# A change to a kernel

A Trainium2 kernel in raw Bass. Each change is traced through the code before it is run; then its result is given, and at the end why.

## The inputs

The reference program's inputs, by name, type and shape:

~~~text
L0_attn_x: float32 [2, 1024, 128]
L0_attn_ln1_w: float32 [128]
L0_attn_ln2_w: float32 [128]
L0_attn_time_decay: float32 [128]
L0_attn_time_first: float32 [128]
L0_attn_time_mix_k: float32 [128]
L0_attn_time_mix_v: float32 [128]
L0_attn_time_mix_r: float32 [128]
L0_attn_W_key: float32 [128, 128]
L0_attn_W_value: float32 [128, 128]
L0_attn_W_recept: float32 [128, 128]
L0_attn_W_out: float32 [128, 128]
L0_attn_time_mix_k2: float32 [128]
L0_attn_time_mix_r2: float32 [128]
L0_attn_W_key2: float32 [128, 512]
L0_attn_W_value2: float32 [512, 128]
L0_attn_W_recept2: float32 [128, 128]
L0_ffn_wg: float32 [128, 8]
L0_ffn_w1: float32 [8, 128, 512]
L0_ffn_b1: float32 [8, 512]
L0_ffn_w2: float32 [8, 512, 128]
L0_ffn_b2: float32 [8, 128]
L1_attn_qk_w: float32 [128, 128]
L1_attn_qk_b: float32 [128]
L1_attn_v_w: float32 [128, 128]
L1_attn_v_b: float32 [128]
L1_attn_hash_a: float32 [10]
L1_ffn_Wg: float32 [8, 128, 512]
L1_ffn_Wu: float32 [8, 128, 512]
L1_ffn_Wd: float32 [8, 512, 128]
~~~

## The kernel

This version passes the check below. Parts that the changes do not touch are left out, as marked.

~~~python
import math
from contextlib import ExitStack
import concourse.bass as bass
from concourse import mybir
ALU = mybir.AluOpType
ACT = mybir.ActivationFunctionType
AX = mybir.AxisListType
F32 = mybir.dt.float32
F16 = mybir.dt.float16
F32R = mybir.dt.float32r
P = 128
B, T, C = 2, 1024, 128
N = B * T
NT = N // P
CH = 512
NC = N // CH
TPC = CH // P
CPB = T // CH
E = 8
H = 512
HC = H // P
TOPK = 2
CAP = TOPK * N // E
HEADS = 16
DH = C // HEADS
HPG = 4
HG = HEADS // HPG
NG = B * HG
GT = T // P
AUG = P // HPG
HASH = DH + 2
U_HASH = 0.75
MASK = 10000.0
SAFE_SCORE = 60.0
RMS_EPS = 1e-6
LN_EPS = 1e-5
WKV_EPS = 1e-8
CLIP = 20.0
W_SCALE = 256.0
LN1, LN2, DECAY, FIRST, MIXK, MIXV, MIXR, MIXK2, MIXR2, B1 = range(10)
NCOLS = B1 + E * HC
class Shared:
    pass
def schedule(chunks, order):
    return [(s - p, p) for s in range(chunks + len(order) - 1) for p in order if 0 <= s - p < chunks]
def chain(eng, sem, count=None):
    count = [0] if count is None else count
    def link(ins):
        count[0] += 1
        ins.then_inc(sem, 1)
        eng.wait_ge(sem, count[0])
    return link
def shifted(buf, c):
    b, o = c // CPB, 1 + (c % CPB) * CH
    return buf[:, b, o:o + CH], buf[:, b, o - 1:o - 1 + CH]
def scale_raw(nc, pool, g, e):
    if e < E:
        pool.wait_ge(g.raw0_in[e // 2], 64)
        nc.gpsimd.tensor_scalar(g.raw0[:, e, :], g.raw0[:, e, :], W_SCALE, 1.0, ALU.mult, ALU.mult).then_inc(g.raw0_scaled, 1)
    if e >= 1:
        pool.wait_ge(g.w0h_ready, e)
        nc.gpsimd.tensor_tensor(g.w0l[:, e - 1, :], g.raw0[:, e - 1, :], g.w0h[:, e - 1, :], ALU.subtract)
def high_part(nc, act, g, e):
    act.wait_ge(g.raw0_scaled, e + 1)
    nc.scalar.activation(g.w0h[:, e, :], g.raw0[:, e, :], ACT.Copy).then_inc(g.w0h_ready, 1)
def time_mix(nc, g, a):
    with ExitStack() as ctx:
        def sb(name, shape, dt=F32):
            return ctx.enter_context(nc.sbuf_tensor(name, shape, dt))
        def sem(name):
            return ctx.enter_context(nc.semaphore(name))
# ... lines 72 to 90 left out
        pb = g.pb
        tr_bank = lambda c: pb[:, c % 2, :]
        k_ps, v_ps, r_ps = pb[:, 2, :], pb[:, 3, :], pb[:, 4, :]
        out_bank = lambda c: pb[:, 5 + c % 2, :]
        x_in = [sem(f"x_in{c}") for c in range(NC)]
        rows_in = sem("rows_in")
# ... lines 97 to 122 left out
            def load_x(c):
                sp.dma_start(g.x0[:, c * TPC:(c + 1) * TPC, :], a.x_tiles[:, c * TPC:(c + 1) * TPC, :]).then_inc(x_in[c], 16)
# ... lines 125 to 193 left out
        def _(dve):
# ... lines 195 to 198 left out
            for c, phase in plan:
                h, sh = shifted(hT, c)
                if phase == 0:
# ... lines 202 to 204 left out
                    if c == 0:
# ... lines 206 to 208 left out
                        link(nc.vector.tensor_scalar(ew[:, 3:4], ew[:, 0:1], -1.0, -CLIP, ALU.mult, ALU.max))
                        nc.vector.tensor_scalar(ew[:, 1:2], ew[:, 3:4], CLIP, None, ALU.min).then_inc(wclip_ready, 1)
                if phase == 2:
                    dve.wait_ge(hT_ready, c + 1)
# ... lines 213 to 286 left out
def channel_mix(nc, g, a):
    with ExitStack() as ctx:
        def sb(name, shape, dt=F32):
            return ctx.enter_context(nc.sbuf_tensor(name, shape, dt))
        def sem(name):
            return ctx.enter_context(nc.semaphore(name))
# ... lines 293 to 311 left out
        pb = g.pb
        tr_bank = lambda c: pb[:, c % 2, :]
        key_bank = lambda n: pb[:, 2 + n % 2, :]
        r_ps = pb[:, 4, :]
        val_bank = lambda c: pb[:, 5 + c % 2, :]
        w_in = sem("cm_w_in")
        ss_ready = sem("cm_ss_ready")
# ... lines 319 to 340 left out
        def _(sp):
            sp.dma_start(w_k[:, :], a.W_key2).then_inc(w_in, 16)
            sp.dma_start(w_v[:, :, :], a.W_value2.rearrange("(k p) c -> p k c", p=P)).then_inc(w_in, 16)
            sp.dma_start(w_r[:, :], a.W_recept2).then_inc(w_in, 16)
        @block.gpsimd
        def _(pool):
            for c, phase in plan:
                if phase == 0:
                    t = slice(c * TPC, (c + 1) * TPC)
                    pool.wait_ge(ms_ready, c + 1)
                    nc.gpsimd.tensor_tensor(rstd[:, t], ms[:, t], g.minus_half[:, 0:TPC], ALU.pow).then_inc(rstd_ready, 1)
                    scale_raw(nc, pool, g, NC + c)
                if phase == 4:
                    pool.wait_ge(vare_ready, c + 1)
                    nc.gpsimd.tensor_tensor(rs[:, c % 2, :], vare[:, c % 2, :], g.minus_half[:, 0:TPC], ALU.pow).then_inc(rs_ready, 1)
            scale_raw(nc, pool, g, E)
# ... lines 357 to 382 left out
        def _(dve):
# ... lines 384 to 386 left out
            for c, phase in plan:
# ... lines 388 to 392 left out
                if phase == 1:
# ... lines 394 to 396 left out
                    for i in range(TPC):
                        t = c * TPC + i
                        last = nc.vector.tensor_scalar(hx[:, c % 2, i, :], g.x1[:, t, :], rstd[:, t:t + 1], None, ALU.mult)
                    last.then_inc(hx_ready, 1)
                if phase == 2:
# ... lines 402 to 417 left out
                if phase == 4:
# ... lines 419 to 433 left out
                    if c >= 2:
                        dve.wait_ge(rs_ready, c - 1)
                    nc.vector.tensor_scalar(vare[:, c % 2, :], mv[:, c % 2, :, 1], LN_EPS, None, ALU.add).then_inc(vare_ready, 1)
                if phase == 5:
                    dve.wait_ge(rs_ready, c + 1)
# ... lines 439 to 478 left out
def route(nc, g, a):
    with ExitStack() as ctx:
        def sb(name, shape, dt=F32):
            return ctx.enter_context(nc.sbuf_tensor(name, shape, dt))
        def sem(name):
            return ctx.enter_context(nc.semaphore(name))
# ... lines 485 to 504 left out
        pb = g.pb
        tr_bank = lambda c: pb[:, c % 2, :]
        logit_ps = pb[:, 2, 0:NT * E].rearrange("p (t e) -> p t e", e=E)
        within_ps = pb[:, 3, 0:E * TOPK * NT]
        total_ps = pb[:, 3, 256:256 + E * TOPK * NT]
        bias_bank = lambda c: pb[:, 4 + c % 2, :]
        w_in = sem("ro_w_in")
        turned = sem("ro_turned")
# ... lines 513 to 529 left out
        def _(sp):
            sp.dma_start(w_g[:, :], a.wg).then_inc(w_in, 16)
            sp.dma_start(b2[:, :], a.b2).then_inc(w_in, 16)
        @block.gpsimd
        def _(pool):
            nc.gpsimd.memset(upper[:, :], 1.0).then_inc(consts_ready, 1)
            nc.gpsimd.memset(ones[:, :], 1.0).then_inc(consts_ready, 1)
            nc.gpsimd.memset(resets[:, :, :], 1.0).then_inc(consts_ready, 1)
            nc.gpsimd.iota(rank[:, :, :], pattern=[[0, NT], [-1, E]], base=E, channel_multiplier=0,
                           allow_small_or_imprecise_dtypes=True).then_inc(consts_ready, 1)
            pool.wait_ge(consts_ready, 4)
            nc.gpsimd.affine_select(out=upper[:, :], in_=upper[:, :], compare_op=ALU.is_ge, fill=0.0,
                                    base=0, pattern=[[1, P]], channel_multiplier=-1).then_inc(consts_ready, 1)
            nc.gpsimd.memset(resets[:, :, 0:1], 0.0).then_inc(consts_ready, 1)
        @block.scalar
        def _(act):
            for c in range(NC):
                cols = slice(c * CH, (c + 1) * CH)
                act.wait_ge(turned, c + 1)
                nc.scalar.activation(xT[:, cols], tr_bank(c), ACT.Copy).then_inc(xT_ready, 1)
                nc.scalar.activation(g.xh[:, cols], tr_bank(c), ACT.Copy).then_inc(xh_ready, 1)
            act.wait_ge(gap_ready, 1)
            nc.scalar.activation(egap[:, :], gap[:, :], ACT.Exp).then_inc(egap_ready, 1)
            for c in range(NC):
                act.wait_ge(gate_turned, c + 1)
                nc.scalar.activation(gT[:, c * CH:(c + 1) * CH], tr_bank(c)[0:E, :], ACT.Copy).then_inc(gT_ready, 1)
        @block.vector
        def _(dve):
# ... lines 558 to 577 left out
            dve.wait_ge(counts_ready, 1)
            flat = lambda buf: buf[:, :, :, :].rearrange("p e k t -> p (e k t)")
            link(nc.vector.tensor_tensor_scan(flat(upto), resets[:, :, :].rearrange("p e n -> p (e n)"), total_ps, 0.0,
                                              ALU.mult, ALU.add))
# ... lines 582 to 585 left out
            dve.wait_ge(egap_ready, 1)
            link(nc.vector.tensor_scalar(esum[:, :], egap[:, :], 1.0, None, ALU.add))
            link(nc.vector.reciprocal(wk[:, 0, :], esum[:, :]))
            link(nc.vector.tensor_tensor(wk[:, 1, :], egap[:, :], wk[:, 0, :], ALU.mult))
# ... lines 590 to 594 left out
            dve.wait_ge(gate_ready, 1)
            link(nc.vector.tensor_scalar(g.gate_down[:, :, :], g.gate[:, :, :], 1.0 / W_SCALE, None, ALU.mult))
            for c in range(NC):
                cols = slice(c * CH, (c + 1) * CH)
# ... lines 599 to 640 left out
def experts(nc, g, a):
    with ExitStack() as ctx:
        def sb(name, shape, dt=F32):
            return ctx.enter_context(nc.sbuf_tensor(name, shape, dt))
        def sem(name):
            return ctx.enter_context(nc.semaphore(name))
        RING = 4
# ... lines 648 to 651 left out
        pb = g.pb
        hid_bank = lambda n: pb[:, n % RING, :]
        out_bank = lambda c: pb[:, 4 + c % 2, :]
        hid_ready = sem("ex_hid_ready")
        b1_ready = sem("ex_b1_ready")
# ... lines 657 to 661 left out
        def chunks(step, e, final):
            for c in range(NC):
                if c < NC - 1:
                    step(0, e, c + 1)
                elif not final:
                    step(0, e + 1, 0)
                step(1, e, c)
        def every_expert(eng, step):
            step(0, 0, 0)
            with eng.Fori(0, E - 1) as e:
                chunks(step, e, False)
            chunks(step, E - 1, True)
        @block.tensor
        def _(pe):
            def step(layer, e, c):
                q = e * NC + c
                if layer == 0:
                    x = slice(c * CH, (c + 1) * CH)
                    for k in range(HC):
                        pe.wait_ge(hh_ready, q * HC + k + 1)
                        w = slice(k * P, (k + 1) * P)
                        for i, (lhs, rhs) in enumerate(((g.w0h, g.xh), (g.w0h, g.xl), (g.w0l, g.xh))):
                            last = nc.tensor.matmul(hid_bank(k), lhs[:, bass.ds(e, 1), w], rhs[:, x], start=(i == 0), stop=(i == 2))
                        last.then_inc(hid_ready, 1)
                else:
                    pe.wait_ge(hl_ready, q * HC + (RING + HC))
                    pe.wait_ge(out_used, q + 1)
                    for i in range(TPC):
                        tok = slice(i * P, (i + 1) * P)
                        for k in range(HC):
                            w2 = slice(H + k * P, H + (k + 1) * P)
                            for j, (lhs, rhs) in enumerate(((hh, g.w0h), (hh, g.w0l), (hl, g.w0h))):
                                last = nc.tensor.matmul(out_bank(c)[:, tok], lhs[:, c % 2, k, tok], rhs[:, bass.ds(e, 1), w2],
                                                        start=(k == 0 and j == 0), stop=(k == HC - 1 and j == 2))
                    last.then_inc(out_ready, 1)
            pe.sem_inc(out_ready, 2)
# ... lines 698 to 700 left out
            def step(layer, e, c):
                if layer == 0:
                    q = e * NC + c
                    act.wait_ge(b1_ready, e + 1)
                    act.wait_ge(out_ready, q + 1)
                    for k in range(HC):
                        n = q * HC + k
                        b1 = b1_now[:, k:k + 1]
                        act.wait_ge(hid_ready, n + 1)
                        act.wait_ge(hl_ready, n + 1)
                        nc.scalar.activation(h32[:, k, :], hid_bank(k), ACT.Relu, scale=1.0 / W_SCALE, bias=b1)
                        nc.scalar.activation(hh[:, c % 2, k, :], hid_bank(k), ACT.Relu, scale=1.0 / W_SCALE,
                                             bias=b1).then_inc(hh_ready, 1)
# ... lines 714 to 716 left out
        def _(dve):
            def step(layer, e, c):
                q = e * NC + c
                if layer == 0:
                    if c == 0:
                        dve.wait_ge(hh_ready, q * HC + RING)
                        nc.vector.tensor_scalar(b1_now[:, :], g.cols[:, bass.ds(e * HC + B1, HC)], 1.0, None, ALU.mult).then_inc(b1_ready, 1)
                    for k in range(HC):
                        dve.wait_ge(hh_ready, q * HC + (k + 1 + RING))
                        nc.vector.tensor_tensor(hl[:, c % 2, k, :], h32[:, k, :], hh[:, c % 2, k, :], ALU.subtract).then_inc(hl_ready, 1)
                else:
                    dve.wait_ge(out_ready, q + 3)
                    for i in range(TPC):
                        t = c * TPC + i
                        last = nc.vector.scalar_tensor_tensor(
                            out=g.moe[:, t, :], in0=out_bank(c)[:, i * C:(i + 1) * C], scalar=g.gate_down_flat[:, bass.ds(e * NT + t, 1)],
                            in1=g.moe[:, t, :], op0=ALU.mult, op1=ALU.add)
                    last.then_inc(out_used, 1)
# ... lines 735 to 737 left out
def project(nc, g, a, m, ctx):
    stage = Shared()
    def sb(name, shape, dt=F32):
        return ctx.enter_context(nc.sbuf_tensor(name, shape, dt))
    def sem(name):
        return ctx.enter_context(nc.semaphore(name))
    NB = 2 * C + HASH
# ... lines 745 to 770 left out
    pb = g.pb
    tr_bank = lambda c: pb[:, c % 2, :]
    qkv_ps = lambda c: pb[:, 2 + 2 * (c % 2):4 + 2 * (c % 2), :].rearrange("p a n -> p (a n)").rearrange("p (t m) -> p t m", m=2 * C)
    w_in = sem("pj_w_in")
    brow_in = sem("pj_brow_in")
# ... lines 776 to 797 left out
    def of_chunk(buf, c):
        b, t0 = c // CPB, (c % CPB) * TPC
        part = buf[:, b * HG:(b + 1) * HG, t0:t0 + TPC]
        return part.rearrange("p g t h d -> p g (t h) d") if len(buf.shape) == 5 else part.rearrange("p g t h -> p g (t h)")
    def sync(sp):
        sp.dma_start(w_raw[:, 0, :], a.qk_w).then_inc(w_in, 16)
        sp.dma_start(w_raw[:, 1, :], a.v_w).then_inc(w_in, 16)
        for lo, v in ((0, a.qk_b), (C, a.v_b), (2 * C, a.hash_a)):
            sp.dma_start(brow[:, lo:lo + v.shape[0]], v.rearrange("(a n) -> a n", a=1)).then_inc(brow_in, 16)
    def gpsimd(pool):
# ... lines 808 to 811 left out
        for c, phase in late_plan:
# ... lines 813 to 815 left out
            if phase == 3:
                pool.wait_ge(qkv_used, c + 1)
                weights = bcast[:, 2 * C:2 * C + DH].rearrange("p (g n d) -> p g n d", g=1, n=1)
                nc.gpsimd.tensor_tensor(of_chunk(hashed, c), of_chunk(g.q, c), weights.broadcast_to([P, HG, TPC * HPG, DH]),
                                        ALU.mult).then_inc(hashed_ready, 1)
        heads = lambda buf: buf.rearrange("p g h -> p (g h)")
        clear_sides(nc, pool, m)
        pool.wait_ge(mx_ready, 1)
# ... lines 824 to 827 left out
    def scalar(act):
        for c, phase in late_plan:
            if phase == 2:
                act.wait_ge(turned, c + 1)
                if c >= 2:
                    act.wait_ge(qkv_ready, c - 1)
                nc.scalar.activation(xT[:, c % 2, :], tr_bank(c), ACT.Copy).then_inc(xT_ready, 1)
            if phase == 3:
                act.wait_ge(qkv_used, c + 1)
                nc.scalar.activation(of_chunk(squares, c), of_chunk(g.q, c), ACT.Square).then_inc(squares_ready, 1)
    def vector(dve):
        link = chain(dve, dve_step)
        for c, phase in plan:
            rows = slice(c * TPC, (c + 1) * TPC)
            if phase == 0:
# ... lines 843 to 847 left out
                link(last)
                nc.vector.tensor_scalar(vare[:, c % 2, :], mv[:, c % 2, :, 1], LN_EPS, None, ALU.add).then_inc(vare_ready, 1)
            if phase == 1:
                dve.wait_ge(rs_ready, c + 1)
# ... lines 852 to 863 left out
            if phase == 3:
# ... lines 865 to 872 left out
                last.then_inc(qkv_used, 1)
        every = lambda buf: buf[:, :, :, :].rearrange("p g t h -> p (g t h)")
        rowsof = lambda buf: buf[:, :, :, :, :].rearrange("p g t h d -> p (g t h) d")
        per_head = lambda buf: buf.rearrange("p g (o h) -> p g o h", o=1).broadcast_to([P, NG, GT, HPG])
        dve.wait_ge(squares_ready, NC)
        link(nc.vector.tensor_reduce(every(nsq), rowsof(squares), AX.X, ALU.add))
# ... lines 879 to 881 left out
        dve.wait_ge(mxall_ready, 1)
        link(nc.vector.tensor_scalar(sc[:, 0, :, :], mxall[:, :, :], 1e-24, None, ALU.max))
        link(nc.vector.reciprocal(sc[:, 2, :, :], sc[:, 0, :, :]))
        nc.vector.tensor_scalar(sc[:, 1, :, :], sc[:, 2, :, :], U_HASH ** 2, None, ALU.mult).then_inc(s2_ready, 1)
        link(nc.vector.tensor_reduce(longest[:, :], mxall[:, :, :].rearrange("p g h -> p (g h)"), AX.X, ALU.max))
        nc.vector.tensor_scalar(g.large[:, :], longest[:, :], SAFE_SCORE * DH ** 0.5, None, ALU.is_gt).then_inc(m.large_ready, 1)
        link(nc.vector.tensor_scalar(every(hq), every(qa), 0.0, None, ALU.is_ge))
        link(nc.vector.tensor_scalar(every(g.qbit), every(hq), 2.0, -1.0, ALU.mult, ALU.add))
        dve.wait_ge(s2_ready, 1)
        link(nc.vector.tensor_tensor(nsq2[:, :, :, :], nsq[:, :, :, :], per_head(sc[:, 1, :, :]), ALU.mult))
        link(nc.vector.tensor_tensor(every(tmp), every(nsq2), every(nsq2), ALU.mult))
        for i, part in enumerate((nsq2, tmp)):
            link(nc.vector.tensor_scalar(every(part), every(part), -1.0, 0.5, ALU.mult, ALU.add))
            link(nc.vector.tensor_scalar(every(part), every(part), bcast[:, 2 * C + DH + i:2 * C + DH + i + 1], None, ALU.mult))
        link(nc.vector.tensor_tensor(every(tmp), every(tmp), every(nsq2), ALU.add))
        dve.wait_ge(s_ready, 1)
        link(nc.vector.tensor_tensor(pk[:, :, :, :], qa[:, :, :, :], per_head(sc[:, 0, :, :]), ALU.mult))
        link(nc.vector.tensor_tensor(every(pk), every(pk), every(tmp), ALU.add))
        nc.vector.tensor_scalar(every(hk), every(pk), 0.0, None, ALU.is_ge).then_inc(hk_ready, 1)
        dve.wait_ge(hk_ready, 1)
        link(nc.vector.tensor_scalar(every(g.kbit), every(hk), MASK, -MASK / 2, ALU.mult, ALU.add))
# ... lines 903 to 941 left out
def one_group(buf, G):
    if len(buf.shape) == 5:
        return buf[:, bass.ds(G, 1), :, :, :].rearrange("p o t h d -> p (o t h) d")
    return buf[:, bass.ds(G, 1), :, :].rearrange("p o t (h d) -> p (o t h) d", d=1)
def side_rows(buf, lo, n):
    return buf[:, :, :, lo:lo + n].rearrange("p t h d -> p (t h) d")
def clear_sides(nc, pool, m):
    nc.gpsimd.memset(m.qs[:, :, :, :], 0.0).then_inc(m.cleared, 1)
    nc.gpsimd.memset(m.ks[:, :, :, :], 0.0).then_inc(m.cleared, 1)
    nc.gpsimd.memset(m.va[:, :, :, :, :], 0.0).then_inc(m.cleared, 1)
    pool.wait_ge(m.cleared, 3)
    nc.gpsimd.memset(m.qs[:, :, :, 0:1], 1.0).then_inc(m.cleared, 1)
    nc.gpsimd.memset(m.ks[:, :, :, 0:1], -MASK / 2).then_inc(m.cleared, 1)
    nc.gpsimd.memset(m.ks[:, :, :, 2:4], 1.0).then_inc(m.cleared, 1)
    nc.gpsimd.memset(m.va[:, :, :, :, DH:DH + 1], 1.0).then_inc(m.cleared, 1)
def write_sides(nc, dve, g, G, qs, ks, scaled, step, ready, with_lift):
    flat = scaled[:, :, :, :].rearrange("p t h d -> p (t h) d")
    nc.vector.tensor_copy(side_rows(ks, 1, 1), one_group(g.kbit, G))
    nc.vector.tensor_copy(side_rows(qs, 1, 1), one_group(g.qbit, G))
    nc.vector.tensor_scalar(flat, one_group(g.q, G), DH ** -0.5, None, ALU.mult)
    if with_lift:
        nc.vector.tensor_copy(side_rows(qs, 2, 1).bitcast(F32R), one_group(g.lift, G))
# ... lines 964 to 973 left out
def maxima(nc, g, a, m, ctx):
    stage = Shared()
    def sb(name, shape, dt=F32):
        return ctx.enter_context(nc.sbuf_tensor(name, shape, dt))
    def sem(name):
        return ctx.enter_context(nc.semaphore(name))
# ... lines 980 to 982 left out
    pb = g.pb
    place = lambda i: pb[:, 2 * i:2 * i + 2, :].rearrange("p a n -> p (a n)")
    USES = GT * HPG
    step = sem("mx_step")
# ... lines 987 to 992 left out
    def vector(dve):
        dve.wait_ge(m.cleared, 7)
        dve.wait_ge(m.large_ready, 1)
        large = dve.value_load(g.large[0:1, 0:1])
        with dve.If(large > 0):
            with dve.Fori(0, NG) as G:
                write_sides(nc, dve, g, G, qs, ks, scaled, step, sides_ready, False)
                dve.wait_ge(turned, 2 * G + 2)
                nc.vector.tensor_copy(qT, place(2))
                nc.vector.tensor_copy(kT, place(3)).then_inc(taken, 1)
                for t in range(GT):
                    for h in range(HPG):
                        n = t * HPG + h
                        dve.wait_ge(s_ready, G * USES + (n + 1))
                        nc.vector.tensor_reduce(peak[:, t, h:h + 1], place(n % 2), AX.X, ALU.max).then_inc(peak_ready, 1)
                dve.wait_ge(peak_ready, G * USES + USES)
                nc.vector.tensor_scalar(one_group(g.lift, G), peak[:, :, :].rearrange("p t (h d) -> p (t h) d", d=1),
                                        -1.0, None, ALU.mult).then_inc(lift_ready, 1)
                dve.wait_ge(lift_ready, G + 1)
    def tensor(pe):
        pe.wait_ge(m.large_ready, 1)
        large = pe.value_load(g.large[0:1, 0:1])
        with pe.If(large > 0):
            with pe.Fori(0, NG) as G:
                pe.wait_ge(sides_ready, G + 1)
                for i, side in enumerate((qs, ks)):
# ... lines 1019 to 1023 left out
                for t in range(GT):
                    for h in range(HPG):
                        n = t * HPG + h
                        if n >= 2:
                            pe.wait_ge(peak_ready, G * USES + (n - 1))
                        part = slice(h * AUG, (h + 1) * AUG)
                        for half in range(2):
                            cols = slice(half * CH, (half + 1) * CH)
                            last = nc.tensor.matmul(place(n % 2)[:, cols], qT[part, t * P:(t + 1) * P], kT[part, cols],
                                                    start=True, stop=True)
                        last.then_inc(s_ready, 1)
# ... lines 1035 to 1037 left out
def attend(nc, g, a, m, ctx, following):
    stage = Shared()
    def sb(name, shape, dt=F32):
        return ctx.enter_context(nc.sbuf_tensor(name, shape, dt))
    def sem(name):
        return ctx.enter_context(nc.semaphore(name))
# ... lines 1044 to 1047 left out
    pb = g.pb
    ring = lambda pos: pb[:, 2 * (pos % 3):2 * (pos % 3) + 2, :].rearrange("p a n -> p (a n)")
    pv_ps = pb[:, 6:8, :].rearrange("p a n -> p (a n)")
    prep_ready = sem("at_prep_ready")
# ... lines 1052 to 1071 left out
    POS = {kind: pos for pos, (kind, n) in enumerate(uses) if kind != "S"}
    LEN = 36
    def place_free(eng, G, pos, first, last):
        back = pos - 3
        if back < 0:
# ... lines 1077 to 1079 left out
            G = G - 1
# ... lines 1081 to 1083 left out
        if kind == "S":
            eng.wait_ge(exp_done, G * (GT * HPG) + (n + 1))
        if kind == "O" and not first:
            eng.wait_ge(o_ready, G)
        if kind == "Q" and not last:
            eng.wait_ge(qT_ready, G + 2)
        if kind == "Q" and last:
            eng.wait_ge(following.xh_ready, 1)
        if kind == "K" and not last:
            eng.wait_ge(kT_ready, G + 2)
    def take_out(dve, G, turned_ps):
        out = turned_ps.rearrange("p (t h r) -> p t h r", t=GT, h=HPG)
        dve.wait_ge(o_turned, G + 1)
        nc.vector.reciprocal(rden[:, :, :].rearrange("p t (h o) -> p t h o", o=1), out[:, :, :, DH:DH + 1]).then_inc(rden_ready, 1)
        dve.wait_ge(rden_ready, G + 1)
        rows = lambda buf: buf.rearrange("p t h d -> p (t h) d")
        nc.vector.tensor_tensor(
            g.ctx[:, bass.ds(G, 1), :, :, :].rearrange("p o t h d -> p (o t h) d"),
            rows(out[:, :, :, 0:DH]),
            rden[:, :, :].rearrange("p t (h o) -> p (t h) o", o=1).broadcast_to([P, GT * HPG, DH]), ALU.mult).then_inc(o_ready, 1)
    def turn_out(pe, G, to):
        pe.wait_ge(oT_ready, G + 1)
        for t in range(GT):
            last = nc.tensor.transpose(to[:, t * P:(t + 1) * P], oT[:, t * P:(t + 1) * P], g.ident[:, :])
        last.then_inc(o_turned, 1)
    def groups(eng, group):
        group(0, 0, True, False)
        with eng.Fori(0, (NG - 2) // 2) as i:
            group(2 * i + 1, 1, False, False)
            group(2 * i + 2, 0, False, False)
        group(NG - 1, 1, False, True)
    def sync(sp):
        for e in range(E):
            if e >= 2:
                sp.wait_ge(raw1_used, e - 1)
            for i, src in enumerate((a.Wg[e], a.Wu[e])):
                sp.dma_start(raw1[:, e % 2, i * H:(i + 1) * H], src).then_inc(raw1_in[e % 2], 16)
            sp.dma_start(raw1[:, e % 2, 2 * H:3 * H].rearrange("p (k c) -> p k c", k=HC),
                         a.Wd[e].rearrange("(k p) c -> p k c", p=P)).then_inc(raw1_in[e % 2], 16)
    def scalar(act):
        def group(G, par, first, last):
            for pos, (kind, n) in enumerate(uses):
                if kind == "S":
                    kt = n // HPG
                    act.wait_ge(s_ready, G * (GT * HPG) + (n + 1))
                    if n % HPG == 0 and not (first and kt < 2):
                        act.wait_ge(pv_done, G * GT + (kt - 1))
                    nc.scalar.activation(ex[:, kt % 2, n % HPG, :], ring(pos), ACT.Exp).then_inc(exp_done, 1)
                if kind == "Q" and last:
                    following.take_x(act, 0, ring(pos)[:, 0:CH])
        groups(act, group)
    def vector(dve):
        def prepare(G, par, first):
            if not first:
                dve.wait_ge(k_turned, G)
            nc.vector.tensor_copy(va[:, par, :, :, 0:DH].rearrange("p t h d -> p (t h) d"), one_group(g.v, G))
            write_sides(nc, dve, g, G, qs, ks, scaled, prep_step, prep_ready, True)
        def take_sides(G, par):
            dve.wait_ge(q_turned, G + 1)
            nc.vector.tensor_copy(qT[:, par, :], ring(POS["Q"])).then_inc(qT_ready, 1)
            dve.wait_ge(k_turned, G + 1)
            nc.vector.tensor_copy(kT[:, par, :], ring(POS["K"])).then_inc(kT_ready, 1)
        def take_pv(G):
            dve.wait_ge(pv_done, (G + 1) * GT)
            nc.vector.tensor_copy(oT[:, :], pv_ps).then_inc(oT_ready, 1)
        def split(G, par):
            raw = raw1[:, par, :]
            high, low = (buf[:, bass.ds(G, 1), :].rearrange("p o n -> p (o n)") for buf in (g.w1h, g.w1l))
            dve.wait_ge(raw1_in[par], (G - par) * 24 + 48)
            nc.vector.tensor_scalar(high, raw, W_SCALE, None, ALU.mult).then_inc(high_ready, 1)
            dve.wait_ge(high_ready, G + 1)
            nc.vector.scalar_tensor_tensor(out=low, in0=raw, scalar=W_SCALE, in1=high, op0=ALU.mult,
                                           op1=ALU.subtract).then_inc(raw1_used, 1)
        def group(G, par, first, last):
            if not first:
                take_pv(G - 1)
                take_out(dve, G - 1, ring(POS["O"]))
            if not last:
                prepare(G + 1, 1 - par, False)
                take_sides(G + 1, 1 - par)
            split(G, par)
            if last:
                following.norm_in_stats(dve, 0)
                following.norm_in(dve, 0)
                following.norm_in_stats(dve, 1)
                following.low_x(dve, 0)
        prepare(0, 0, True)
        take_sides(0, 0)
        groups(dve, group)
        take_pv(NG - 1)
    def last_out(dve):
        take_out(dve, NG - 1, pv_ps)
    def tensor(pe):
        def warm(count):
            for _ in range(count):
                nc.tensor.matmul(pv_ps[:, 0:CH], g.ident[:, :], g.x0[:, 0:TPC, :].rearrange("p t c -> p (t c)"), start=True, stop=True)
        def turn(src, kind, done):
            for t in range(GT):
                last = nc.tensor.transpose(ring(POS[kind])[:, t * P:(t + 1) * P],
                                           src[:, t, :, :].rearrange("p h r -> p (h r)"), g.ident[:, :])
            last.then_inc(done, 1)
        def values(G, par, kt, half, first):
            if half == 0:
                pe.wait_ge(exp_done, G * (GT * HPG) + (kt + 1) * HPG)
                if kt == 0 and not first:
                    pe.wait_ge(oT_ready, G)
            for h in range(HPG):
                cols = slice(half * CH, (half + 1) * CH)
                last = nc.tensor.matmul(pv_ps[h * AUG:(h + 1) * AUG, cols], va[:, par, kt, h, :], ex[:, kt % 2, h, cols],
                                        start=(kt == 0), stop=(kt == GT - 1))
            if half == 1:
                last.then_inc(pv_done, 1)
        def group(G, par, first, last_group):
            pe.wait_ge(kT_ready, G + 1)
            pe.wait_ge(qT_ready, G + 1)
            for pos, (kind, n) in enumerate(uses):
                if kind == "S":
                    kt, h = n // HPG, n % HPG
                    place_free(pe, G, pos, first, last_group)
                    part = slice(h * AUG, (h + 1) * AUG)
                    for half in range(2):
                        cols = slice(half * CH, (half + 1) * CH)
                        last = nc.tensor.matmul(ring(pos)[:, cols], kT[part, par, kt * P:(kt + 1) * P], qT[part, par, cols],
                                                start=True, stop=True)
                    last.then_inc(s_ready, 1)
                    if h in (1, 3):
                        if kt >= 1:
                            values(G, par, kt - 1, h // 2, first)
                        elif not first:
                            values(G - 1, 1 - par, GT - 1, h // 2, False)
                        else:
                            warm(1)
                if kind == "O" and not first:
                    place_free(pe, G, pos, first, last_group)
                    turn_out(pe, G - 1, ring(POS["O"]))
                if kind in "QK" and not last_group:
                    place_free(pe, G, pos, first, last_group)
                    if kind == "Q":
                        pe.wait_ge(prep_ready, G + 2)
                    turn(qs if kind == "Q" else ks, kind, q_turned if kind == "Q" else k_turned)
                if kind == "Q" and last_group:
                    place_free(pe, G, pos, first, last_group)
                    following.turn_x(pe, 0, ring(pos)[:, 0:CH])
        warm(3)
        pe.wait_ge(prep_ready, 1)
        turn(qs, "Q", q_turned)
        turn(ks, "K", k_turned)
        warm(1)
        groups(pe, group)
        values(NG - 1, 1, GT - 1, 0, False)
        values(NG - 1, 1, GT - 1, 1, False)
    def turn_last(pe):
        turn_out(pe, NG - 1, pv_ps)
    stage.sync = sync
    stage.scalar = scalar
    stage.last_out = last_out
    stage.turn_last = turn_last
    stage.vector = vector
    stage.tensor = tensor
    return stage
def feed(nc, g, a, m, ctx):
    stage = Shared()
    def sb(name, shape, dt=F32):
        return ctx.enter_context(nc.sbuf_tensor(name, shape, dt))
    def sem(name):
        return ctx.enter_context(nc.semaphore(name))
    LAG = 2
    STEPS = E * HC
    silu, h32, hh, hl, sums = m.silu, m.h32, m.hh, m.hl, m.sums
    eye = sb("fd_eye", [P, P], F16)
    xT, xn, z, y = m.xT, m.xn, m.z, m.y
    stats = sb("fd_stats", [P, TPC, 6])
    mv_in = sb("fd_mv_in", [P, TPC, 2])
    mv_out = sb("fd_mv_out", [P, TPC, 2])
    vare = sb("fd_vare", [P, 2, TPC])
    rs = sb("fd_rs", [P, 2, TPC])
    steps = [0]
    pb = g.pb
    gate_ps = lambda k: pb[:, 2 * (k % 2), :]
    up_ps = lambda k: pb[:, 2 * (k % 2) + 1, :]
    sum_ps = lambda c: pb[:, 4 + c % 2, :]
    turn_ps = pb[:, 6, :]
    eye_ready = sem("fd_eye_ready")
    in_vare_ready = sem("fd_in_vare_ready")
    in_rs_ready = sem("fd_in_rs_ready")
    x_ready = sem("fd_x_ready")
    x_turned = sem("fd_x_turned")
    xT_ready = sem("fd_xT_ready")
    xh_ready = sem("fd_xh_ready")
    xl_ready = sem("fd_xl_ready")
    gate_ready = sem("fd_gate_ready")
    up_ready = sem("fd_up_ready")
    silu_ready = sem("fd_silu_ready")
    h_ready = sem("fd_h_ready")
    hh_ready = sem("fd_hh_ready")
    hl_ready = sem("fd_hl_ready")
    added = sem("fd_added")
    summed = sem("fd_summed")
    sums_ready = sem("fd_sums_ready")
    sums_turned = sem("fd_sums_turned")
    out_vare_ready = sem("fd_out_vare_ready")
    out_rs_ready = sem("fd_out_rs_ready")
    y_ready = sem("fd_y_ready")
    stored = [sem(f"fd_stored{i}") for i in range(2)]
    dve_step = sem("fd_dve_step")
    def whole(eng, step, mid, late):
        for c in range(NC):
            for k in range(HC):
                step(c, 0, k)
            mid(c)
            with eng.Fori(1, E // 2) as e:
                for k in range(HC):
                    step(c, e, k)
            late(c)
            with eng.Fori(E // 2, E) as e:
                for k in range(HC):
                    step(c, e, k)
    def wait(eng, sem, value):
        if not (isinstance(value, int) and value <= 0):
            eng.wait_ge(sem, value)
    def take_x(act, c, ps):
        cols = slice(c * CH, (c + 1) * CH)
        act.wait_ge(x_turned, c + 1)
        if c >= 1:
            act.wait_ge(xl_ready, c)
        nc.scalar.activation(xT[:, :], ps, ACT.Copy).then_inc(xT_ready, 1)
        nc.scalar.activation(g.xh[:, cols], ps, ACT.Copy).then_inc(xh_ready, 1)
    def norm_stats(link, mv, of):
        for i in range(TPC):
            last = nc.vector.bn_stats(stats[:, i, :], of[:, i * C:(i + 1) * C])
        link(last)
        for i in range(TPC):
            last = nc.vector.bn_aggr(mv[:, i, :], stats[:, i, :])
        link(last)
    def norm_in_stats(dve, c):
        link = chain(dve, dve_step, steps)
        b, t0, rows = c // CPB, (c % CPB) * TPC, slice(c * TPC, (c + 1) * TPC)
        zc = z[:, c % 2, :]
        link(nc.vector.tensor_tensor(
            zc.rearrange("p (t g n) -> p t g n", t=TPC, g=HG),
            g.x0[:, rows, :].rearrange("p t (g n) -> p t g n", g=HG),
            g.ctx[:, b * HG:(b + 1) * HG, t0:t0 + TPC, :, :].rearrange("p g t h d -> p t g (h d)"), ALU.add))
        norm_stats(link, mv_in, zc)
        nc.vector.tensor_scalar(vare[:, 0, :], mv_in[:, :, 1], LN_EPS, None, ALU.add).then_inc(in_vare_ready, 1)
    def norm_in(dve, c):
        dve.wait_ge(in_rs_ready, c + 1)
        for i in range(TPC):
            last = nc.vector.tensor_scalar(xn[:, i, :], z[:, c % 2, i * C:(i + 1) * C], mv_in[:, i, 0:1], rs[:, 0, i:i + 1],
                                           ALU.subtract, ALU.mult)
        last.then_inc(x_ready, 1)
    def low_x(dve, c):
        dve.wait_ge(xh_ready, c + 1)
        nc.vector.tensor_tensor(g.xl[:, c * CH:(c + 1) * CH], xT[:, :], g.xh[:, c * CH:(c + 1) * CH],
                                ALU.subtract).then_inc(xl_ready, 1)
    def turn_x(pe, c, ps):
        pe.wait_ge(x_ready, c + 1)
        for i in range(TPC):
            last = nc.tensor.transpose(ps[:, i * P:(i + 1) * P], xn[:, i, :], g.ident[:, :])
        last.then_inc(x_turned, 1)
    def sync(sp):
        for c in range(NC):
            sp.wait_ge(y_ready, c + 1)
            sp.dma_start(a.out_tiles[:, c * TPC:(c + 1) * TPC, :], y[:, c % 2, :, :]).then_inc(stored[c % 2], 16)
        sp.wait_ge(stored[0], 16 * (NC // 2))
        sp.wait_ge(stored[1], 16 * (NC // 2))
    def gpsimd(pool):
        nc.gpsimd.memset(eye[:, :], 0.0).then_inc(eye_ready, 1)
        pool.wait_ge(eye_ready, 1)
        nc.gpsimd.affine_select(out=eye[:, :], in_=eye[:, :], compare_op=ALU.not_equal, fill=W_SCALE,
                                base=0, pattern=[[-1, P]], channel_multiplier=1).then_inc(eye_ready, 1)
        def rsqrt_in(c):
            pool.wait_ge(in_vare_ready, c + 1)
            nc.gpsimd.tensor_tensor(rs[:, 0, :], vare[:, 0, :], g.minus_half[:, 0:TPC], ALU.pow).then_inc(in_rs_ready, 1)
        def rsqrt_out(c):
            pool.wait_ge(out_vare_ready, c + 1)
            nc.gpsimd.tensor_tensor(rs[:, 1, :], vare[:, 1, :], g.minus_half[:, 0:TPC], ALU.pow).then_inc(out_rs_ready, 1)
        rsqrt_in(0)
        rsqrt_in(1)
        for c in range(NC):
            if c >= 1:
                rsqrt_out(c - 1)
            if c < NC - 2:
                rsqrt_in(c + 2)
        rsqrt_out(NC - 1)
    def scalar(act):
        def take_sums(c):
            act.wait_ge(summed, c + 1)
            if c >= 1:
                act.wait_ge(sums_turned, c)
            nc.scalar.activation(sums[:, :], sum_ps(c), ACT.Copy, scale=1.0 / W_SCALE).then_inc(sums_ready, 1)
        def high(n, k):
            act.wait_ge(h_ready, n + 1)
            wait(act, added, n - 2)
            nc.scalar.activation(hh[:, k, :], h32[:, k % 2, :], ACT.Copy).then_inc(hh_ready, 1)
        def step(c, e, k):
            n = c * STEPS + e * HC + k
            act.wait_ge(gate_ready, n + 1)
            wait(act, h_ready, n - 1)
            nc.scalar.activation(silu[:, k % 2, :], gate_ps(k), ACT.Silu, scale=1.0 / W_SCALE).then_inc(silu_ready, 1)
            if not (isinstance(n, int) and n == 0):
                high(n - 1, (k - 1) % HC)
            if c >= 1 and isinstance(e, int) and k == LAG:
                take_sums(c - 1)
        whole(act, step, lambda c: None, lambda c: take_x(act, c + 1, turn_ps) if c < NC - 1 else None)
        high(NC * STEPS - 1, HC - 1)
        take_sums(NC - 1)
    def vector(dve, before):
        link = chain(dve, dve_step, steps)
        def norm_out_stats(c):
            dve.wait_ge(sums_turned, c + 1)
            norm_stats(link, mv_out, sum_ps(c))
            nc.vector.tensor_scalar(vare[:, 1, :], mv_out[:, :, 1], LN_EPS, None, ALU.add).then_inc(out_vare_ready, 1)
        def norm_out(c):
            dve.wait_ge(out_rs_ready, c + 1)
            if c >= 2:
                dve.wait_ge(stored[c % 2], 16)
            for i in range(TPC):
                last = nc.vector.tensor_scalar(y[:, c % 2, i, :], sum_ps(c)[:, i * C:(i + 1) * C], mv_out[:, i, 0:1],
                                               rs[:, 1, i:i + 1], ALU.subtract, ALU.mult)
            last.then_inc(y_ready, 1)
        def low(n, k):
            dve.wait_ge(hh_ready, n + 1)
            wait(dve, added, n - 2)
            nc.vector.tensor_tensor(hl[:, k, :], h32[:, k % 2, :], hh[:, k, :], ALU.subtract).then_inc(hl_ready, 1)
        def step(c, e, k):
            n = c * STEPS + e * HC + k
            dve.wait_ge(up_ready, n + 1)
            dve.wait_ge(silu_ready, n + 1)
            wait(dve, hl_ready, n - 1)
            nc.vector.scalar_tensor_tensor(out=h32[:, k % 2, :], in0=up_ps(k), scalar=1.0 / W_SCALE, in1=silu[:, k % 2, :],
                                           op0=ALU.mult, op1=ALU.mult).then_inc(h_ready, 1)
            if not (isinstance(n, int) and n == 0):
                low(n - 1, (k - 1) % HC)
        def mid(c):
            if c == 0:
                before.last_out(dve)
            if c < NC - 1:
                norm_in(dve, c + 1)
            if c >= 1:
                norm_out_stats(c - 1)
        def late(c):
            if c < NC - 1:
                low_x(dve, c + 1)
            if c < NC - 2:
                norm_in_stats(dve, c + 2)
            if c >= 1:
                norm_out(c - 1)
        whole(dve, step, mid, late)
        low(NC * STEPS - 1, HC - 1)
        norm_out_stats(NC - 1)
        norm_out(NC - 1)
    def tensor(pe, before):
        def begin(c):
            if c >= 2:
                pe.wait_ge(y_ready, c - 1)
            nc.tensor.matmul(sum_ps(c), eye[:, :], g.xh[:, c * CH:(c + 1) * CH], start=True, stop=False, skip_group_check=True)
        def end(c):
            nc.tensor.matmul(sum_ps(c), eye[:, :], g.xl[:, c * CH:(c + 1) * CH], start=False, stop=True,
                             skip_group_check=True).then_inc(summed, 1)
        def turn_sums(c):
            pe.wait_ge(sums_ready, c + 1)
            for i in range(TPC):
                last = nc.tensor.transpose(sum_ps(c)[:, i * P:(i + 1) * P], sums[:, i * P:(i + 1) * P], g.ident[:, :])
            last.then_inc(sums_turned, 1)
        def add(c, e, k, n):
            pe.wait_ge(hl_ready, n + 1)
            wd = slice(2 * H + k * P, 2 * H + (k + 1) * P)
            for w, h in ((g.w1h, hh), (g.w1h, hl), (g.w1l, hh)):
                last = nc.tensor.matmul(sum_ps(c), w[:, bass.ds(e, 1), wd], h[:, k, :], start=False, stop=False,
                                        skip_group_check=True)
            last.then_inc(added, 1)
        def step(c, e, k):
            n = c * STEPS + e * HC + k
            x = slice(c * CH, (c + 1) * CH)
            if isinstance(e, int) and e == 0 and k == 0:
                pe.wait_ge(xl_ready, c + 1)
            wait(pe, silu_ready, n - 1)
            wait(pe, h_ready, n - 1)
            for ps, lo, done in ((gate_ps(k), 0, gate_ready), (up_ps(k), H, up_ready)):
                w = slice(lo + k * P, lo + (k + 1) * P)
                for i, (lhs, rhs) in enumerate(((g.w1h, g.xh), (g.w1h, g.xl), (g.w1l, g.xh))):
                    last = nc.tensor.matmul(ps, lhs[:, bass.ds(e, 1), w], rhs[:, x], start=(i == 0), stop=(i == 2))
                last.then_inc(done, 1)
            if k >= LAG:
                add(c, e, k - LAG, n - LAG)
            elif isinstance(e, int) and e == 0:
                if c >= 1:
                    add(c - 1, E - 1, k - LAG + HC, n - LAG)
                    if k == LAG - 1:
                        end(c - 1)
                        begin(c)
            else:
                add(c, e - 1, k - LAG + HC, n - LAG)
        pe.wait_ge(eye_ready, 2)
        pe.wait_ge(xl_ready, 1)
        begin(0)
        def mid(c):
            if c == 0:
                before.turn_last(pe)
            if c >= 1:
                turn_sums(c - 1)
        def late(c):
            if c < NC - 1:
                turn_x(pe, c + 1, turn_ps)
        whole(pe, step, mid, late)
        for k in range(HC - LAG, HC):
            add(NC - 1, E - 1, k, NC * STEPS - HC + k)
        end(NC - 1)
        turn_sums(NC - 1)
    stage.sync = sync
    stage.gpsimd = gpsimd
    stage.scalar = scalar
    stage.vector = vector
    stage.tensor = tensor
    stage.take_x = take_x
    stage.norm_in_stats = norm_in_stats
    stage.norm_in = norm_in
    stage.low_x = low_x
    stage.turn_x = turn_x
    stage.xh_ready = xh_ready
    return stage
def layer1(nc, g, a):
    with ExitStack() as ctx:
        def sb(name, shape, dt=F32):
            return ctx.enter_context(nc.sbuf_tensor(name, shape, dt))
        m = Shared()
        m.qs = sb("qs", [P, GT, HPG, AUG])
        m.ks = sb("ks", [P, GT, HPG, AUG])
        m.scaled = sb("scaled", [P, GT, HPG, DH])
        m.qT = sb("qT", [P, 2, T], F32R)
        m.kT = sb("kT", [P, 2, T], F32R)
        m.va = sb("va", [P, 2, GT, HPG, AUG])
        m.ex = sb("ex_scores", [P, 2, HPG, T])
        m.cleared = ctx.enter_context(nc.semaphore("cleared"))
        m.large_ready = ctx.enter_context(nc.semaphore("large_ready"))
        m.hh = sb("fd_hh", [P, HC, CH], F16)
        m.hl = sb("fd_hl", [P, HC, CH], F16)
        idle = m.ex[:, :, :, :].rearrange("p a h t -> p (a h t)")
        m.xT_project, m.silu, m.h32 = (idle[:, i * 2 * CH:(i + 1) * 2 * CH].rearrange("p (a n) -> p a n", a=2) for i in range(3))
        m.sums = idle[:, 6 * CH:7 * CH]
        m.w_raw = idle[:, 7 * CH:7 * CH + 2 * C].rearrange("p (a n) -> p a n", a=2)
        m.w_T = idle[:, 8 * CH:8 * CH + 2 * C]
        m.squares = g.x1[:, :, :].rearrange("p t c -> p (t c)").rearrange("p (g t h d) -> p g t h d", g=NG, t=GT, h=HPG)
        m.oT = g.x1[:, 0:GT, :].rearrange("p t c -> p (t c)")
        m.xn = g.x1[:, GT:GT + TPC, :]
        m.xT = g.x1[:, GT + TPC:GT + 2 * TPC, :].rearrange("p t c -> p (t c)")
        m.z = g.moe[:, 0:2 * TPC, :].rearrange("p (a t) c -> p a (t c)", a=2)
        m.y = g.moe[:, 2 * TPC:4 * TPC, :].rearrange("p (a t) c -> p a t c", a=2)
        pj = project(nc, g, a, m, ctx)
        mx = maxima(nc, g, a, m, ctx)
        fd = feed(nc, g, a, m, ctx)
        at = attend(nc, g, a, m, ctx, fd)
        block = ctx.enter_context(nc.Block())
        @block.sync
        def _(sp):
            pj.sync(sp)
            at.sync(sp)
            fd.sync(sp)
        @block.gpsimd
        def _(pool):
            pj.gpsimd(pool)
            fd.gpsimd(pool)
        @block.scalar
        def _(act):
            pj.scalar(act)
            at.scalar(act)
            fd.scalar(act)
        @block.vector
        def _(dve):
            pj.vector(dve)
            mx.vector(dve)
            at.vector(dve)
            fd.vector(dve, at)
        @block.tensor
        def _(pe):
            pj.tensor(pe)
            mx.tensor(pe)
            at.tensor(pe)
            fd.tensor(pe, at)
def mixture0(nc, ctx, g):
    g.w0h = ctx.enter_context(nc.sbuf_tensor("w0h", [P, E, 2 * H], F16))
    g.w0l = ctx.enter_context(nc.sbuf_tensor("w0l", [P, E, 2 * H], F16))
    g.raw0 = ctx.enter_context(nc.sbuf_tensor("raw0", [P, E, 2 * H], F32))
def mixture1(nc, ctx, g):
    g.w1h = ctx.enter_context(nc.sbuf_tensor("w1h", [P, E, 3 * H], F16))
    g.w1l = ctx.enter_context(nc.sbuf_tensor("w1l", [P, E, 3 * H], F16))
def globals_(nc, ctx, g):
    def sb(name, shape, dt=F32):
        return ctx.enter_context(nc.sbuf_tensor(name, shape, dt))
    def sem(name):
        return ctx.enter_context(nc.semaphore(name))
    g.pb = ctx.enter_context(nc.psum_tensor("pb", [P, 8, CH], F32))
    g.x0 = sb("x0", [P, NT, C])
    g.x1 = sb("x1", [P, NT, C])
    g.ident = sb("ident", [P, P])
    g.minus_half = sb("minus_half", [P, NT])
    g.cols = sb("cols", [P, NCOLS])
    g.gate = sb("gate", [P, E, NT])
    g.gate_down = sb("gate_down", [P, E, NT])
    g.gate_down_flat = g.gate_down[:, :, :].rearrange("p e t -> p (e t)")
    g.moe = sb("moe", [P, NT, C])
    g.xh = sb("xh", [P, N], F16)
    g.xl = sb("xl", [P, N], F16)
    g.raw0_scaled = sem("raw0_scaled")
    g.w0h_ready = sem("w0h_ready")
    g.q = sb("q", [P, NG, GT, HPG, DH])
    g.v = sb("v", [P, NG, GT, HPG, DH])
    g.ctx = sb("ctx", [P, NG, GT, HPG, DH])
    g.qbit = sb("qbit", [P, NG, GT, HPG])
    g.kbit = sb("kbit", [P, NG, GT, HPG])
    g.lift = sb("lift", [P, NG, GT, HPG])
    g.large = sb("large", [P, 1], mybir.dt.int32)
    g.raw0_in = [sem(f"raw0_in{i}") for i in range(E // 2)]
    g.cols_ready = sem("cols_ready")
    g.junk_done = sem("junk_done")
_INS = ['L0_attn_x', 'L0_attn_ln1_w', 'L0_attn_ln2_w', 'L0_attn_time_decay', 'L0_attn_time_first', 'L0_attn_time_mix_k',
# ... lines 1600 to 1603 left out
def inputs(a, aps):
    (a.x, a.ln1_w, a.ln2_w, a.decay, a.first, a.mix_k, a.mix_v, a.mix_r, a.W_key, a.W_value, a.W_recept, a.W_out,
     a.mix_k2, a.mix_r2, a.W_key2, a.W_value2, a.W_recept2, a.wg, a.w1, a.b1, a.w2, a.b2, a.qk_w, a.qk_b, a.v_w, a.v_b,
     a.hash_a, a.Wg, a.Wu, a.Wd) = aps
    a.x_tiles = a.x.rearrange("b (t p) c -> p (b t) c", p=P)
def program(nc, *aps):
    with ExitStack() as ctx:
        g, a = Shared(), Shared()
        inputs(a, aps[:-1])
        a.out_tiles = aps[-1].rearrange("b (t p) c -> p (b t) c", p=P)
        globals_(nc, ctx, g)
        with ExitStack() as weights:
            mixture0(nc, weights, g)
            time_mix(nc, g, a)
            channel_mix(nc, g, a)
            route(nc, g, a)
            experts(nc, g, a)
        with ExitStack() as weights:
            mixture1(nc, weights, g)
            layer1(nc, g, a)
_OUTS = [((B, T, C), 'float32')]
def kernel(**inputs):
    import numpy as _np
    import concourse.bacc as _bacc
    from concourse import mybir as _mybir
    from concourse.bass_utils import run_bass_kernel_spmd as _run
    nc = _bacc.Bacc("TRN2", target_bir_lowering=False, num_devices=1)
    arrays, args = {}, []
    for name in _INS:
        a = _np.ascontiguousarray(inputs[name])
        arrays[f"in_{name}_dram"] = a
        args.append(nc.dram_tensor(f"in_{name}_dram", a.shape, _mybir.dt.from_np(a.dtype), kind="ExternalInput").ap())
    for i, (shape, dtype) in enumerate(_OUTS):
        dt = _mybir.dt.from_np(_np.dtype(dtype))
        args.append(nc.dram_tensor(f"out_{i}_dram", shape, dt, kind="ExternalOutput").ap())
# ... lines 1639 to 1642 left out
~~~

## The check

Each version is built for the chip and then run in the instruction-level simulator with its race detector on. The run must end, and the outputs must be finite and agree with the reference within bounds. A version can fail by a data race, a semaphore race, a deadlock, NaN or inf, wrong values, a read of memory that it has not written, or a refusal by the build. The simulator fills memory that was never written with NaN and refuses most reads of bytes that still belong to an earlier tile. The race detector takes semaphore waits and drains, with what follows from them, as order. Queue order serves between TensorE's matmuls and transposes, except in the row-tile case below; on another engine it does not order a compute instruction's write after an earlier compute instruction's read, whatever the distance. It also counts as data races, when nothing orders them, two engines on one PSUM bank and 32-partition quadrant, reads included; two matmuls from different row tiles of one tiling mode into one bank and quadrant; and two Pool instructions in which different Q7 cores both read or both write the same 16 partitions, the cores being counted from each operand's start partition. A wait on an engine's compute instruction covers its earlier compute instructions. Most reads of SBUF or PSUM bytes last written under another tensor's name are refused, padding included.

## Change 1, to the kernel above

~~~diff
--- before.py
+++ after.py
@@ -1286,18 +1286,18 @@
     y_ready = sem("fd_y_ready")
     stored = [sem(f"fd_stored{i}") for i in range(2)]
     dve_step = sem("fd_dve_step")
-    def whole(eng, step, mid, late):
+    def whole(eng, step, beside):
         for c in range(NC):
             for k in range(HC):
                 step(c, 0, k)
-            mid(c)
-            with eng.Fori(1, E // 2) as e:
-                for k in range(HC):
-                    step(c, e, k)
-            late(c)
-            with eng.Fori(E // 2, E) as e:
-                for k in range(HC):
-                    step(c, e, k)
+            for part in range(3):
+                beside(c, part)
+                with eng.Fori(1 + 2 * part, 3 + 2 * part) as e:
+                    for k in range(HC):
+                        step(c, e, k)
+            beside(c, 3)
+            for k in range(HC):
+                step(c, E - 1, k)
     def wait(eng, sem, value):
         if not (isinstance(value, int) and value <= 0):
             eng.wait_ge(sem, value)
@@ -1384,7 +1384,7 @@
                 high(n - 1, (k - 1) % HC)
             if c >= 1 and isinstance(e, int) and k == LAG:
                 take_sums(c - 1)
-        whole(act, step, lambda c: None, lambda c: take_x(act, c + 1, turn_ps) if c < NC - 1 else None)
+        whole(act, step, lambda c, part: take_x(act, c + 1, turn_ps) if part == 2 and c < NC - 1 else None)
         high(NC * STEPS - 1, HC - 1)
         take_sums(NC - 1)
     def vector(dve, before):
@@ -1414,21 +1414,20 @@
                                            op0=ALU.mult, op1=ALU.mult).then_inc(h_ready, 1)
             if not (isinstance(n, int) and n == 0):
                 low(n - 1, (k - 1) % HC)
-        def mid(c):
-            if c == 0:
+        def beside(c, part):
+            if part == 0 and c == 0:
                 before.last_out(dve)
-            if c < NC - 1:
+            if part == 0 and c >= 1:
+                norm_out_stats(c - 1)
+            if part == 1 and c < NC - 1:
                 norm_in(dve, c + 1)
-            if c >= 1:
-                norm_out_stats(c - 1)
-        def late(c):
-            if c < NC - 1:
+            if part == 2 and c >= 1:
+                norm_out(c - 1)
+            if part == 2 and c < NC - 1:
                 low_x(dve, c + 1)
-            if c < NC - 2:
+            if part == 3 and c < NC - 2:
                 norm_in_stats(dve, c + 2)
-            if c >= 1:
-                norm_out(c - 1)
-        whole(dve, step, mid, late)
+        whole(dve, step, beside)
         low(NC * STEPS - 1, HC - 1)
         norm_out_stats(NC - 1)
         norm_out(NC - 1)
@@ -1477,15 +1476,14 @@
         pe.wait_ge(eye_ready, 2)
         pe.wait_ge(xl_ready, 1)
         begin(0)
-        def mid(c):
-            if c == 0:
+        def beside(c, part):
+            if part == 0 and c == 0:
                 before.turn_last(pe)
-            if c >= 1:
+            if part == 0 and c >= 1:
                 turn_sums(c - 1)
-        def late(c):
-            if c < NC - 1:
+            if part == 2 and c < NC - 1:
                 turn_x(pe, c + 1, turn_ps)
-        whole(pe, step, mid, late)
+        whole(pe, step, beside)
         for k in range(HC - LAG, HC):
             add(NC - 1, E - 1, k, NC * STEPS - HC + k)
         end(NC - 1)
~~~

### Trace

1. The hunks, in order.
- `whole(eng, step, beside)`: each chunk c becomes static e=0, `beside(c,0)`, Fori(1,3), `beside(c,1)`, Fori(3,5), `beside(c,2)`, Fori(5,7), `beside(c,3)`, then static e=E-1=7. Previously e=7 was the last trip of a Fori.
- Scalar: `take_x(act, c + 1, turn_ps)` (bank 6, xT, g.xh, xT_ready, xh_ready) sits at part 2, between e=4 and e=5.
- Vector: last_out and norm_out_stats at part 0; norm_in at part 1; norm_out and then low_x at part 2; norm_in_stats at part 3 (xn, z, mv_in, mv_out, stats, vare, y, xl).
- Tensor: turn_last and turn_sums at part 0, turn_x at part 2 (banks 4 to 7).

2. Trip coverage: e = 0, then 1,2 then 3,4 then 5,6 then 7. All eight are covered, with n = 32c + 4e + k unbroken. For c=0, n runs 0 to 31. Counts of gate_ready, up_ready, h_ready, hh_ready, hl_ready and added stay one per step. `bass.ds(e, 1)` with e=7 is a static slice inside w1h's 8 experts, so indexing closes.

3. Does the static e=7 trigger code meant for e=0? Tensor tests `isinstance(e, int) and e == 0` for both the xl_ready wait and the cross-chunk add. At e=7, k=0 it takes the last branch, `add(c, e - 1, k - LAG + HC, n - LAG)`, i.e. expert 6, k=2. That is right. In vector, `n == 0` holds only at the very first step. Scalar's `high` test is the same.

4. Scalar has one more test: `if c >= 1 and isinstance(e, int) and k == LAG: take_sums(c - 1)`. It does not ask for e == 0. Before, the only integer e was 0. Now e=7 is an integer also, so each chunk c>=1 runs take_sums(c-1) twice, at e=0,k=2 and at e=7,k=2. Each run does `.then_inc(sums_ready, 1)`. The consumer's `pe.wait_ge(sums_ready, c + 1)` counts one per chunk. This needs following.

5. Chunk 1, first run (n=34): ACT waits summed>=1, reads bank 4, writes sums, sums_ready=1. PE at part 0 runs turn_sums(0): waits 1, transposes sums into bank 4, sums_turned=1. DVE then runs norm_out_stats(0) and, at part 2, norm_out(0) out of bank 4.

6. Chunk 1, second run (n=62): `summed >= 1` holds already, and take_sums(0) has no sums_turned wait. Does it race at once? ACT waited gate_ready 63, produced by PE after turn_sums(0), which orders the sums rewrite after the transposes. In the same step `act.wait_ge(h_ready, n + 1)` inside high(61) gives h_ready>=62, which DVE raises after norm_out(0) of part 2, so the bank 4 read is ordered after DVE's reads. The next PE write to bank 4 is begin(2) at n=65, after silu_ready>=64, which ACT raises at step 63 after this take_sums. This extra run is itself ordered. It overwrites sums with already turned data and leaves sums_ready=2.

7. Chunk 2: PE ends chunk 1's sum at n=65 (`end(c - 1)`, summed=2). ACT's proper take_sums(1) comes at n=66, after silu of 66 and high(65): it waits summed>=2 and sums_turned>=1, reads bank 5 and writes sums; sums_ready becomes 3.
PE reaches `beside(2, 0)` after n=67 and calls turn_sums(1), whose wait is `sums_ready >= 2`. That was satisfied in chunk 1 by the extra increment, so the wait no longer covers take_sums(1).

8. Does another wait of PE order it? At n=67 PE waits silu_ready>=66 (silu of step 65), h_ready>=66, and in add(2,0,1,65) hl_ready>=66. Low(65) needs hh_ready 66, i.e. high(65). On ACT both silu 65 and high(65) stand before take_sums(1) in the queue, and nothing waited on stands after it. In the other direction, ACT's take_sums(1) waits sums_turned>=1 only, raised by turn_sums(0).
So PE's transposes, which read `sums` and write bank 5, are unordered with ACT's copy, which reads bank 5 and writes `sums`. Both an SBUF conflict on sums and a PSUM bank 5 conflict result. The Trainium skill's PSUM page says two engines on one bank and quadrant must be kept apart by semaphore.

9. Could the program stop before chunk 2? Part 1 `norm_in(dve, 1)` waits in_rs_ready 2; the Pool order rsqrt_in(0), rsqrt_in(1), rsqrt_in(2), rsqrt_out(0), rsqrt_in(3) matches DVE's order norm_in_stats(2) in chunk 0, norm_out_stats(0) and norm_in_stats(3) in chunk 1. turn_x(1) at part 2 waits x_ready 2, raised at DVE's part 1; take_x waits x_turned 2; low_x waits xh_ready 2. Before turn_x PE needs only hl through step 17, which DVE issues in step 18, before its part 2. No cycle.

10. Moved buffers. norm_in_stats(2) rewrites mv_in after norm_in(1) read it on DVE; the `link` after the z add waits on a later DVE instruction and so covers that read. It writes z slot 0, last read by norm_in(0), while norm_in(1) reads slot 1. Pool rewrites rs[:,0] only after in_vare_ready, raised after those links. xn is rewritten by norm_in(c+1) after low_x(c), which waited xh_ready, itself after x_turned. turn_x(1) writes bank 6 after x_ready, behind last_out's reads on DVE. These close.

11. Is it a semaphore race instead? All sums_ready increments come from ACT in one order, so the value 2 always means the same increment; the wait is simply too low. Wrong values would also follow, since stale turned sums may be transposed for chunk 1, but the unordered access is met first and on any schedule. The forecast is a data race between ACT's take_sums(1) and PE's turn_sums(1) on `sums` and bank 5, in chunk 2.

Verdict before the run: it fails with a data race (chance of passing: 3 in 100).

### Result

The version failed with a data race.

~~~text
RaceCondition: Single-core race (core 0)
READ(ex_scores) without proper synchronization with prior op WRITE(ex_scores) which is Activation instruction #773, but this READ is only synchronized with Activation instructions through #772.
Prior Instruction I-3378 : ACT Activation wait:S[fd_sums_turned]>=1 out=[dt.float32@ex_scores_set+3072:[[8192, 128], [1, 512]]] in=[dt.float32@pb_set+2560:[[4096, 128], [1, 512]], 0, 0.00390625, 0] func=ActivationFunctionType.Copy  update:S[fd_sums_ready]++1
Current Instruction I-7782 :  PE Matmult wait:S[fd_sums_ready]>=2 out=[dt.float32@pb_set+2560:[[4096, 128], [1, 128]]] in=[dt.float32@ident_set:[[128, 128], [1, 128]], dt.float32@ex_scores_set+3072:[[8192, 128], [1, 128]]] start_tensor_calc=True stop_tensor_calc=True is_transpose=True tile_size=(128, 128) tile_position=(0, 0) 
~~~

## Trying a fix

Steps 4 to 8 found it: offset 3072 in `ex_scores` is `sums`, 2560 in `pb` is bank 5, I-3378 is `take_sums(1)`, I-7782 is `turn_sums(1)`. The `take_sums` test must exclude the static e=7; the tensor tests already name `e == 0`.

~~~diff
--- before.py
+++ after.py
@@ -1383,5 +1383,5 @@
             if not (isinstance(n, int) and n == 0):
                 high(n - 1, (k - 1) % HC)
-            if c >= 1 and isinstance(e, int) and k == LAG:
+            if c >= 1 and isinstance(e, int) and e == 0 and k == LAG:
                 take_sums(c - 1)
         whole(act, step, lambda c, part: take_x(act, c + 1, turn_ps) if part == 2 and c < NC - 1 else None)
~~~

With `e == 0` in the test, each chunk's sums are taken once inside the loop nest and once after it for the last chunk, so `sums_ready` reaches 4 and `sums_ready >= c + 1` again names the matching copy. The four-part interleave stays. A fault hidden later, in chunks 2 and 3, is the remaining risk; the moved buffers `xn`, `z`, `mv_in` and bank 6 appear covered by `x_ready`, `xh_ready` and the links. Chance of passing: 94 in 100.

The patched version passed the check.

The run confirms that the copy and the transposes are ordered again and that the moved calls pass the check as patched. Nothing shows it beyond the simulator, since the patched version was not run on a chip. The patch cures the fault by removing the surplus copy and its increment. It adds no wait and gives up nothing of the four-part interleave. The count of 4 is made of three copies inside the loop nest, for chunks 0 to 2, and one after it, for chunk 3.

## Why change 1 failed

The deciding rule is the count in the code: a wait for the c-th increment names the c-th copy only while the copying of each chunk's sums raises `sums_ready` once. Before the change e=7 was a trip of a Fori, so its `e` was not a Python integer, and `isinstance(e, int)` alone meant the first trip.

A chip could be harmed: no wait holds the transposes behind the copy, and the Trainium skill's PSUM page says colliding accesses to a bank and quadrant corrupt data.

The trace in hindsight. Steps 4, 6 and 7 decided it: the test without `e == 0`, the second increment, and the wait for 2 met early. Step 8 found no other PE wait covering the copy, and the message agrees. The result bears out step 11's choice of a data race over a semaphore race, and confirms the `sums` side of the pair; the bank 5 conflict follows from the code but is not what the message reports. That stale sums would be transposed was not observed. The pass of the patched version bears out steps 9 and 10 on the moved calls in the simulator.

To carry over. When any trip of a loop is peeled into static code, check every `isinstance(e, int)` test that stood for "first trip", and recount the semaphore increments per chunk that it guards.
